# A change to a kernel

A Trainium2 kernel in raw Bass. Each change is traced through the code before it is run; then its result is given, and at the end why.

## The inputs

The reference program's inputs, by name, type and shape:

~~~text
L0_attn_hidden_states: float32 [4, 2048, 256]
L0_attn_in_proj_w: float32 [1024, 256]
L0_attn_conv_w: float32 [512, 4]
L0_attn_conv_b: float32 [512]
L0_attn_x_proj_w: float32 [96, 512]
L0_attn_dt_proj_w: float32 [512, 64]
L0_attn_dt_proj_b: float32 [512]
L0_attn_A_log: float32 [512, 16]
L0_attn_D_param: float32 [512]
L0_attn_out_proj_w: float32 [256, 512]
L0_ffn_wqkv: float32 [2, 256, 1536]
L0_ffn_q_scale: float32 [2, 64]
L0_ffn_k_scale: float32 [2, 64]
L0_ffn_wo: float32 [2, 512, 256]
L0_ffn_ln_g: float32 [2, 256]
L0_ffn_ln_b: float32 [2, 256]
L0_ffn_w1: float32 [2, 256, 1364]
L0_ffn_b1: float32 [2, 1364]
L0_ffn_w2: float32 [2, 682, 256]
L0_ffn_b2: float32 [2, 256]
L1_attn_Wq: float32 [256, 256]
L1_attn_bq: float32 [256]
L1_attn_Wk: float32 [256, 256]
L1_attn_bk: float32 [256]
L1_attn_Wv: float32 [256, 256]
L1_attn_bv: float32 [256]
L1_attn_gamma: float32 [256]
L1_attn_beta: float32 [256]
L1_ffn_gate_w: float32 [64, 256]
L1_ffn_gate_b: float32 [64]
L1_ffn_w1: float32 [64, 176, 256]
L1_ffn_w2: float32 [64, 256, 176]
L1_ffn_w3: float32 [64, 176, 256]
L1_ffn_ws1: float32 [352, 256]
L1_ffn_ws2: float32 [256, 352]
L1_ffn_ws3: float32 [352, 256]
~~~

## The kernel

This version passes the check below. Parts that the changes do not touch are left out, as marked.

~~~python
from contextlib import ExitStack
import numpy as np
import concourse.bass as bass
from concourse import mybir
from concourse.alu_op_type import AluOpType as ALU
F32 = mybir.dt.float32
BF16 = mybir.dt.bfloat16
I32 = mybir.dt.int32
ACT = mybir.ActivationFunctionType
AX = mybir.AxisListType
P = 128
B, L, D = 4, 2048, 256
T = B * L
NT = T // P
WPB = L // P
CH = 512
CT = CH // P
NC = T // CH
# ... lines 19 to 23 left out
HID = int(D * 4 * 2 / 3)
# ... lines 25 to 30 left out
SLOTS = 70
NS = 5
DI, NST, WC, R = 512, 16, 4, 64
Q = DI // P
CPB = L // CH
# ... lines 36 to 46 left out
BJ = -(-HID // NJ)
# ... lines 48 to 54 left out
def program(nc, A, out, book):
# ... lines 56 to 65 left out
    def rows(stage, slot, n, shift=0):
        at = (stage * SLOTS + slot) * P + shift
        return xs[at:at + n, :]
# ... lines 69 to 91 left out
    def sb(name, shape, dt=F32):
        return ctx.enter_context(nc.sbuf_tensor(name + tag, shape, dt))
    def ps(name, cols):
        return ctx.enter_context(nc.psum_tensor(name + tag, [P, cols], F32))
    def sem(name):
        return nc.alloc_semaphore(name + tag)
    return sb, ps, sem
def setup(nc, ctx, A, rows, tabs, ident, identb, mhalf, zrow):
    sb, ps, sem = allocators(nc, ctx)
# ... lines 101 to 104 left out
        sem(n) for n in ("id0", "zrow", "tab_load", "ltab", "zeros", "tabs"))
    s_id1 = sem("id1")
    with nc.Block() as block:
# ... lines 108 to 112 left out
            pool.memset(identb[:], 0.0).then_inc(s_id0, 1)
            pool.wait_ge(s_id0, 1)
            for m in (ident, identb):
                pool.affine_select(out=m[:], in_=m[:], compare_op=ALU.not_equal, fill=1.0, base=0,
                                   pattern=[[-1, P]], channel_multiplier=1).then_inc(s_id1, 1)
        @block.vector
        def _(dve):
            dve.wait_ge(s_load, 16 * (1 + 6 * NL))
            for l in range(NL):
                dve.tensor_tensor(out=ltab[:, l], in0=base[:], in1=fac[:, l:l + 1, :].to_broadcast([P, WPB, 4 * DK]),
                                  op=ALU.mult).then_inc(s_ltab, 1)
        @block.sync
        def _(sp):
            sp.dma_start(base[:], A["c_rotary"].rearrange("w p c -> p w c")).then_inc(s_load, 16)
            for l in range(NL):
                for q, nm in enumerate(("L0_ffn_q_scale", "L0_ffn_k_scale")):
                    s = A[nm][l:l + 1, :]
                    o = 2 * q * DK
                    for dst, src in ((o, s), (o + DK, s[:, HK:DK]), (o + DK + HK, s[:, 0:HK])):
                        n = src.shape[1]
                        sp.dma_start(fac[:, l, dst:dst + n], src.to_broadcast([P, n])).then_inc(s_load, 16)
            sp.wait_ge(s_zrow, 1)
            for s in range(NS - 1):
                for b in range(B):
                    sp.dma_start(rows(s, tile_slot(b * WPB), 1, -1), zrow[0:1, :]).then_inc(s_zeros, 16)
            for l in range(NL):
                sp.wait_ge(s_ltab, l + 1)
                sp.dma_start(tabs[l * L:(l + 1) * L, :].rearrange("(w p) c -> p w c", p=P),
                             ltab[:, l]).then_inc(s_tabs, 16)
            sp.wait_ge(s_zeros, 16 * (NS - 1) * B)
            sp.wait_ge(s_tabs, 16 * NL)
def mamba(nc, ctx, A, rows, x_in, ssm_out, ident, mhalf):
    sb, ps, sem = allocators(nc, ctx)
    NG, BANKS, STEPS = 4, 4, Q * 4
    TILES = STEPS * 4
    dl_d = nc.dram_tensor("delta_rows", [2, DI, CH], F32).ap()
    du_d = nc.dram_tensor("drive_rows", [2, DI, CH], F32).ap()
    bc_d = nc.dram_tensor("bc_rows", [2, 2 * NST, CH], F32).ap()
    w_in = sb("w_in", [P, DH, 2 * DI])
    w_xp = sb("w_xp", [P, Q, R + 2 * NST])
    w_dt = sb("w_dt", [R, DI])
    w_out = sb("w_out", [P, Q, D])
    cw = sb("cw", [P, Q, WC])
    cb, dtb, dpar = (sb(n, [P, Q]) for n in ("cb", "dtb", "dpar"))
    am = sb("am", [P, Q, 4, NG])
    skipw = sb("skipw", [P, Q, P])
    taps = sb("taps", [P, Q, WC, P])
    fold = sb("fold", [P, 32])
    one = sb("one", [P, 1])
    xin = sb("xin", [P, CT, D])
    nst, nmv, nrs, nnb = sb("nst", [P, CT, 6]), sb("nmv", [P, CT, 2]), sb("nrs", [P, CT]), sb("nnb", [P, CT])
    xT = sb("mxT", [P, DH, CH])
# ... lines 165 to 174 stand in the diff
    p_acc = ps("p_acc", CH)
    p_f = [ps(f"p_f{k}", CH) for k in range(3)]
    s_win, s_w, s_x, s_sxn, s_st, s_bw = (sem("m_" + n) for n in ("win", "weights", "x", "sxn", "st", "bw"))
    s_rep, s_bcr = ([sem(f"m_{n}{k}") for k in range(2)] for n in ("rep", "bcr"))
    s_dw = [sem(f"m_dw{q}") for q in range(Q)]
    s_one, s_aexp, s_aneg, s_skipw, s_fold, s_taps = (
        sem("m_" + n) for n in ("one", "aexp", "aneg", "skipw", "fold", "taps"))
    s_nst, s_nmv, s_nva, s_nrs, s_nnb, s_nrm = (sem("m_" + n) for n in ("nst", "nmv", "nva", "nrs", "nnb", "nrm"))
    s_tr, s_inx, s_inz, s_xp, s_dt, s_ac, s_op = (sem("m_" + n) for n in ("tr", "inx", "inz", "xp", "dt", "ac", "op"))
# ... lines 184 to 193 stand in the diff
            def turn(f):
                pe.wait_ge(s_nrm, f + 1)
                for h, k in ((0, 2), (1, 0)):
                    if f > 0:
                        pe.wait_ge(s_zr, 4 * (f - 1) + 2 + h)
                    for j in range(CT):
                        ins = pe.transpose(p_f[k][:, j * P:(j + 1) * P], xin[:, j, h * P:(h + 1) * P], ident[:])
                ins.then_inc(s_tr, 1)
            def project(k, o, done):
                for h in range(DH):
                    ins = pe.matmul(p_f[k][:], w_in[:, h, o:o + P], xT[:, h], start=(h == 0), stop=(h == DH - 1))
                ins.then_inc(done, 1)
            def in_x(f, q):
                if q == 0:
                    pe.wait_ge(s_xT, f + 1)
                    if f > 0:
                        pe.wait_ge(s_zr, 4 * f)
                elif q == 3:
                    pe.wait_ge(s_xr, 4 * f + 1)
                project((q + 1) % 3, q * P, s_inx)
            def convolve(f, q):
                if q < 3:
                    pe.wait_ge(s_xr, 4 * f + q + 2)
                else:
                    pe.wait_ge(s_u, 4 * f + 1)
                for i in range(WC):
                    ins = pe.matmul(p_f[(q + 2) % 3][:], taps[:, q, i], xr[:, q, i:i + CH], start=(i == 0),
                                    stop=(i == WC - 1))
                ins.then_inc(s_cv, 1)
# ... lines 223 to 229 stand in the diff
                    pe.wait_ge(s_xd, f + 1)
                elif q == 3:
                    pe.wait_ge(s_rl, 4 * f + 1)
                pe.matmul(p_f[(q + 1) % 3][:], w_dt[:, q * P:(q + 1) * P], xd[0:R, :], start=True,
                          stop=True).then_inc(s_dt, 1)
            def out_proj(e, j):
                half = j // 2
                if j == 0:
                    pe.wait_ge(s_yz, 4 * e + 4)
                if j % 2 == 0:
                    if e + 2 < NC:
                        pe.wait_ge(s_rl, 4 * (e + 2) + 2 + half)
                    elif e + 2 == NC:
                        pe.wait_ge(s_zr, 4 * (NC - 1) + 2 + half)
                    else:
                        pe.wait_ge(s_so, 2 * e)
                for q in range(Q):
                    ins = pe.matmul(p_f[2 - 2 * half][:, (j % 2) * D:(j % 2 + 1) * D],
                                    sz[e % 2][:, q, j * P:(j + 1) * P], w_out[:, q, :], start=(q == 0), stop=(q == Q - 1))
                ins.then_inc(s_op, 1)
            def in_z(f, q):
                if q == 0:
                    pe.wait_ge(s_rl, 4 * f + 4)
                elif q == 3:
                    pe.wait_ge(s_zr, 4 * f + 1)
                elif f > 1:
                    pe.wait_ge(s_so, 2 * (f - 2) + q)
                else:
                    pe.wait_ge(s_rl, 4 * f + 1 + q)
                project((q + 1) % 3, DI + q * P, s_inz)
            def front(c, n):
                if n in (8, 9, 10, 11) and c > 0:
                    out_proj(c - 1, n - 8)
                f = c + 2 if n > 13 else c + 1
                if f < 0 or f >= NC:
                    return
                if n == 0:
                    in_x(f, 2)
                    in_x(f, 3)
                elif n in (1, 2, 3, 4):
                    convolve(f, n - 1)
                elif n == 5:
                    x_proj(f)
                elif n in (6, 7):
                    dt_proj(f, 2 * n - 12)
                    dt_proj(f, 2 * n - 11)
                elif n in (11, 12):
                    in_z(f, n - 11)
                elif n == 13:
                    in_z(f, 2)
                    in_z(f, 3)
                elif n == 14:
                    turn(f)
                elif n == 15:
                    in_x(f, 0)
                    in_x(f, 1)
            def add_states(c, q, g):
                s = (c * Q + q) * NG + g
# ... lines 288 to 295 stand in the diff
                ins.then_inc(s_ac, 1)
            pe.wait_ge(s_win, 16)
            for c in (-2, -1):
                if c == -1:
                    pe.wait_ge(s_w, 16 * WLOADS)
                    pe.wait_ge(s_taps, 1)
                for n in range(STEPS):
                    front(c, n)
            pe.wait_ge(s_skipw, 1)
            pe.wait_ge(s_fold, 1)
            for c in range(NC):
                for n in range(STEPS):
                    front(c, n)
                    add_states(c, n // NG, n % NG)
            for j in range(4):
                out_proj(NC - 1, j)
        @block.scalar
        def _(act):
            def norm(f):
                act.wait_ge(s_nnb, f + 1)
                for j in range(CT):
                    ins = act.activation(xin[:, j], xin[:, j], ACT.Identity, bias=nnb[:, j:j + 1],
                                         scale=nrs[:, j:j + 1])
                ins.then_inc(s_nrm, 1)
            def turn(f):
                if f > 0:
                    act.wait_ge(s_inz, 4 * f)
                act.wait_ge(s_tr, f + 1)
                act.activation(xT[:, 0], p_f[2][:], ACT.Copy)
                act.activation(xT[:, 1], p_f[0][:], ACT.Copy).then_inc(s_xT, 1)
            def in_x(f, q):
                if q == 0:
                    act.wait_ge(s_carry, f + 1)
                act.wait_ge(s_inx, 4 * f + q + 1)
                act.activation(xr[:, q, WC - 1:], p_f[(q + 1) % 3][:], ACT.Copy).then_inc(s_xr, 1)
            def in_z(f, q):
                if q == 0 and f > 1:
                    act.wait_ge(s_op, 4 * (f - 1))
# ... lines 334 to 345 stand in the diff
                act.activation(sz[c % 2][:], sz[c % 2][:], ACT.Silu).then_inc(s_sz, 1)
                act.preload_act_table_set("natural_log_exp_and_others")
            def x_proj(f):
                if f > 0:
                    act.wait_ge(s_dt, 4 * f)
                    act.wait_ge(s_bw, 16 * f)
                act.wait_ge(s_xp, f + 1)
                act.activation(xd[:], p_f[0][0:96, :], ACT.Copy).then_inc(s_xd, 1)
            def dt_proj(f, q):
                if f > 0:
                    act.wait_ge(s_dw[q], 32 * f)
                act.wait_ge(s_dt, 4 * f + q + 1)
                act.activation(ee[:, q], p_f[(q + 1) % 3][:], ACT.Abs, bias=dtb[:, q:q + 1])
                act.activation(dl[:, q], p_f[(q + 1) % 3][:], ACT.Relu, bias=dtb[:, q:q + 1]).then_inc(s_rl, 1)
            def softplus(f, half):
                m, e = 2 * f + half + 1, ee[:, 2 * half:2 * half + 2]
                act.wait_ge(s_rl, 4 * f + 2 * half + 2)
                act.activation(e, e, ACT.Exp, scale=-1.0).then_inc(s_ea, 1)
                act.wait_ge(s_ea, m)
                act.activation(e, e, ACT.Ln, bias=one[:]).then_inc(s_ln, 1)
            def out_proj(e, half):
                if half == 0 and e > 0:
                    act.wait_ge(s_st, 16 * e)
                act.wait_ge(s_op, 4 * e + 2 * half + 2)
                act.activation(so[:, 2 * half:2 * half + 2].rearrange("p j d -> p (j d)"), p_f[2 - 2 * half][:],
                               ACT.Copy).then_inc(s_so, 1)
            def front(c, n):
                if n == 2 and c >= 0:
                    silu_z(c)
                if n in (10, 12) and c > 0:
                    out_proj(c - 1, (n - 10) // 2)
                if n == 13 and c + 2 < NC:
                    norm(c + 2)
                f = c + 2 if n > 14 else c + 1
                if f < 0 or f >= NC:
                    return
                if n in (0, 1):
                    in_x(f, 2 * n)
                    in_x(f, 2 * n + 1)
                elif n in (3, 5):
                    silu_u(f, (n - 3) // 2)
                elif n == 6:
                    x_proj(f)
                elif n == 7:
                    dt_proj(f, 0)
                    dt_proj(f, 1)
                elif n == 8:
                    softplus(f, 0)
                    dt_proj(f, 2)
                elif n == 9:
                    dt_proj(f, 3)
                elif n == 10:
                    softplus(f, 1)
                elif n in (12, 13):
                    in_z(f, n - 12)
                elif n == 14:
                    in_z(f, 2)
                    in_z(f, 3)
# ... lines 404 to 413 stand in the diff
                if g == 0:
                    act.wait_ge(s_rep[use % 2], 128 * (use // 2 + 1))
                for j in range(4):
                    i = (use * NG + g) * 4 + j
                    if i >= BANKS:
                        save_last(i - BANKS)
                    act.activation(p_h[:, (i % BANKS) * CH:(i % BANKS + 1) * CH], dlrep[use % 2][:, j], ACT.Exp,
                                   scale=am[:, q, j, g:g + 1]).then_inc(s_ex, 1)
            for n in range(STEPS):
                front(-2, n)
            act.wait_ge(s_w, 16 * WLOADS)
            act.wait_ge(s_one, 1)
            for n in range(STEPS):
                front(-1, n)
                if n == 6:
                    act.activation(am[:], am[:], ACT.Exp).then_inc(s_aexp, 1)
            act.wait_ge(s_aneg, 1)
            for c in range(NC):
                for n in range(STEPS):
                    decay(c, n // NG, n % NG)
                    front(c, n)
            out_proj(NC - 1, 0)
            out_proj(NC - 1, 1)
        @block.vector
        def _(dve):
            def stats(c):
                dve.wait_ge(s_x, 16 * (c + 1))
                for j in range(CT):
                    ins = dve.bn_stats(nst[:, j], xin[:, j])
                ins.then_inc(s_nst, 1)
                dve.wait_ge(s_nst, c + 1)
                for j in range(CT):
                    ins = dve.bn_aggr(nmv[:, j], nst[:, j])
                ins.then_inc(s_nmv, 1)
                dve.wait_ge(s_nmv, c + 1)
                dve.tensor_scalar(nnb[:], nmv[:, :, 0], -1.0, None, ALU.mult)
                dve.tensor_scalar(nrs[:], nmv[:, :, 1], 1e-5, None, ALU.add).then_inc(s_nva, 1)
            def scan(i):
# ... lines 452 to 470 stand in the diff
                                  in1=crep[c % 2][:, s % NG], op=ALU.mult).then_inc(s_hc, 1)
            def gate(c, q):
                dve.wait_ge(s_sz, c + 1)
                dve.wait_ge(s_ac, (c * Q + q + 1) * NG)
                dve.tensor_tensor(out=sz[c % 2][:, q], in0=p_acc[:], in1=sz[c % 2][:, q], op=ALU.mult).then_inc(s_yz, 1)
            dve.memset(one[:], 1.0).then_inc(s_one, 1)
            stats(0)
            dve.wait_ge(s_w, 16 * WLOADS)
            for q in range(Q):
                for i in range(WC):
                    ins = dve.tensor_scalar(taps[:, q, i], ident[:], cw[:, q, i:i + 1], None, ALU.mult)
            ins.then_inc(s_taps, 1)
            stats(1)
            dve.tensor_reduce(fold[:], ident[:].rearrange("p (a m) -> p m a", a=4), AX.X, ALU.add).then_inc(s_fold, 1)
            for q in range(Q):
                ins = dve.tensor_scalar(skipw[:, q], ident[:], dpar[:, q:q + 1], None, ALU.mult)
            ins.then_inc(s_skipw, 1)
            dve.wait_ge(s_aexp, 1)
            dve.tensor_scalar(am[:], am[:], -1.0, None, ALU.mult).then_inc(s_aneg, 1)
            scan(0)
            for c in range(NC):
                for n in range(STEPS):
                    for j in range(4):
# ... lines 494 to 500 stand in the diff
                    if n == 5 and c + 2 < NC:
                        stats(c + 2)
            gate(NC - 1, Q - 1)
        @block.gpsimd
        def _(pool):
            def rstd(c):
                pool.wait_ge(s_nva, c + 1)
                pool.tensor_tensor(out=nrs[:], in0=nrs[:], in1=mhalf[:, 0:CT], op=ALU.pow).then_inc(s_nrs, 1)
                pool.wait_ge(s_nrs, c + 1)
                pool.tensor_tensor(out=nnb[:], in0=nnb[:], in1=nrs[:], op=ALU.mult).then_inc(s_nnb, 1)
            def carry(f):
                if f > 0:
                    pool.wait_ge(s_cv, 4 * f)
                if f % CPB == 0:
                    pool.memset(xr[:, :, 0:WC - 1], 0.0).then_inc(s_carry, 1)
# ... lines 516 to 526 stand in the diff
                if g == 0:
                    pool.wait_ge(s_rep[use % 2], 128 * (use // 2 + 1))
                if g == 0 and q == 0:
                    pool.wait_ge(s_bcr[c % 2], 128 * (c // 2 + 1))
                if s > 1:
                    pool.wait_ge(s_sc, 4 * (s - 1))
                pool.tensor_tensor(out=db[s % 2][:], in0=durep[use % 2][:],
                                   in1=brep[c % 2][:, g:g + 1, :].to_broadcast([P, 4, CH]),
                                   op=ALU.mult).then_inc(s_db, 1)
            carry(0)
            rstd(0)
            rstd(1)
# ... lines 539 to 552 stand in the diff
                if c > 0:
                    sp.wait_ge(s_tr, c)
                    sp.wait_ge(s_sxn, 16 * c)
                sp.dma_start(xin[:], tiles(x_in[c * CH:(c + 1) * CH, :])).then_inc(s_x, 16)
            def store_xn(c):
                sp.wait_ge(s_nrm, c + 1)
                sp.dma_start(tiles(rows(0, chunk_slot(c), CH)), xin[:]).then_inc(s_sxn, 16)
            def store_out(e):
                sp.wait_ge(s_so, 2 * e + 2)
                sp.dma_start(tiles(ssm_out[(e + 1) * CH:(e + 2) * CH, :]), so[:]).then_inc(s_st, 16)
            def spread_bc(f):
                k = f % 2
                sp.wait_ge(s_xd, f + 1)
# ... lines 566 to 572 stand in the diff
                        sp.dma_start(dst[32 * a:32 * a + 32].rearrange("p g t -> p (g t)"),
                                     bc_d[k, o + 4 * a:o + 4 * a + 4, :].rearrange("g t -> (g t)").unsqueeze(0)
                                     .to_broadcast([32, NG * CH])).then_inc(s_bcr[k], 16)
            def store_delta(f, q):
                sp.wait_ge(s_sp, 4 * f + q + 1)
                sp.dma_start(dl_d[f % 2, q * P:(q + 1) * P, :], dl[:, q]).then_inc(s_dw[q], 16)
                sp.wait_ge(s_du, 4 * f + q + 1)
                sp.dma_start(du_d[f % 2, q * P:(q + 1) * P, :], du[:, q]).then_inc(s_dw[q], 16)
            def spread_delta(c, q):
                use = c * Q + q
                if use > 1:
                    sp.wait_ge(s_ex, 16 * (use - 1))
                    sp.wait_ge(s_db, NG * (use - 1))
                sp.wait_ge(s_dw[q], 32 * (c + 1))
                for dst, src in ((dlrep, dl_d), (durep, du_d)):
                    for a in range(4):
                        sp.dma_start(dst[use % 2][32 * a:32 * a + 32], src[c % 2, q * P:(q + 1) * P, :].rearrange(
                            "(j p) t -> p j t", p=32)).then_inc(s_rep[use % 2], 16)
            load_x(0)
            sp.dma_start(w_in[:], A["L0_attn_in_proj_w"].rearrange("(c p) n -> p c n", p=P)).then_inc(s_win, 16)
            sp.dma_start(cw[:], A["L0_attn_conv_w"].rearrange("(q p) n -> p q n", p=P)).then_inc(s_w, 16)
            for dst, nm in ((cb, "L0_attn_conv_b"), (dtb, "L0_attn_dt_proj_b"), (dpar, "L0_attn_D_param")):
                for q in range(Q):
                    sp.dma_start(dst[:, q:q + 1], A[nm].unsqueeze(1)[q * P:(q + 1) * P, :]).then_inc(s_w, 16)
            sp.dma_start(w_xp[:], A["L0_attn_x_proj_w"].rearrange("(q p) n -> p q n", p=P)).then_inc(s_w, 16)
            sp.dma_start(w_dt[:], A["L0_attn_dt_proj_w"]).then_inc(s_w, 16)
            for a in range(4):
                sp.dma_start(am[32 * a:32 * a + 32].rearrange("p q j g -> p (q j) g"),
                             A["L0_attn_A_log"][:, 4 * a:4 * a + 4].rearrange("(r p) g -> p r g", p=32)).then_inc(s_w, 16)
            sp.dma_start(w_out[:], A["L0_attn_out_proj_w"].rearrange("(q p) n -> p q n", p=P)).then_inc(s_w, 16)
            store_xn(0)
            load_x(1)
            spread_bc(0)
            store_xn(1)
            store_delta(0, 0)
            spread_delta(0, 0)
            for q in (1, 2, 3):
                store_delta(0, q)
            for c in range(NC):
                spread_delta(c, 1)
                if c + 2 < NC:
                    load_x(c + 2)
                spread_delta(c, 2)
                if c + 1 < NC:
                    spread_bc(c + 1)
                spread_delta(c, 3)
                if c + 1 < NC:
                    for q in range(Q):
                        store_delta(c + 1, q)
                if c > 0:
                    store_out(c - 1)
                if c + 1 < NC:
                    spread_delta(c + 1, 0)
                if c + 2 < NC:
                    store_xn(c + 2)
            store_out(NC - 1)
            sp.wait_ge(s_sxn, 16 * NC)
            sp.wait_ge(s_st, 16 * NC)
WLOADS = 20
def attention(nc, ctx, A, rows, tabs, l, ident, identb, mhalf, xb_d):
    sb, ps, sem = allocators(nc, ctx, f"_{l}")
    wqkv = sb("wqkv", [P, DH, 3 * INNER])
    wo = sb("wo", [P, INNER // P, D])
    hx = [sb(f"hx{k}", [P, D]) for k in range(2)]
    tab = [sb(f"tab{k}", [P, 4, DK]) for k in range(2)]
    mskb, msk = sb("mskb", [P, 2, 2 * P], BF16), sb("msk", [P, 2, 2 * P])
    res = [sb(f"res{k}", [P, D]) for k in range(2)]
    xo = [sb(f"xo{k}", [P, D]) for k in range(2)]
    hT = sb("hT", [P, DH, P])
    sq = sb("sq", [P, 2 * INNER])
    n2 = [sb(f"n2{k}", [P, 2 * H]) for k in range(2)]
    rn = [sb(f"rn{k}", [P, 2 * H]) for k in range(2)]
    qsc = [sb(f"qsc{u}", [P, H]) for u in range(RING)]
    rc, rsn = sb("rot_cos", [P, 2 * INNER]), sb("rot_sin", [P, 2 * INNER])
    qkT = [sb(f"qkT{u}", [P, 2 * INNER]) for u in range(RING)]
    vv = [sb(f"v{u}", [P, INNER]) for u in range(RING)]
    prob, probT = [sb(f"prob{h}", [P, H // 2, 2 * P]) for h in "AB"], sb("probT", [P, H // 2, 2, P])
    nb = sb("nb", [P, H])
    den = [sb(f"den{k}", [P, H]) for k in range(2)]
    rden = sb("rden", [P, H])
    o_sb, oT = sb("o_sb", [P, INNER]), sb("oT", [P, INNER])
    p_qk, p_v, p_s, p_t, p_o = (ps(n, w) for n, w in (
        ("p_qk", 2 * INNER), ("p_v", INNER), ("p_s", 2 * INNER), ("p_t", 2 * INNER), ("p_o", INNER)))
    ZR = 4
    NZ = NE * CAP // (ZR * P)
    slot_zeros = sb("slot_zeros", [P, ZR * EXT]) if l == 0 else None
    s_w, s_none, s_zeros, s_zeroed = (sem(n) for n in ("a_weights", "a_none", "a_zeros", "a_zeroed"))
    s_hx, s_tab, s_res, s_out = ([sem(f"a_{n}{k}") for k in range(2)] for n in ("hx", "tab", "res", "out"))
    s_hT, s_qk, s_v, s_qkT, s_oT, s_wo = (sem("a_" + n) for n in ("hT", "qk", "v", "qkT", "oT", "wo"))
    s_s, s_nb, s_exp, s_pt, s_pe, s_pa, s_pv = (
        [sem(f"a_{n}{h}") for h in "AB"] for n in ("s", "nb", "exp", "pt", "pe", "pa", "pv"))
    s_mskb, s_msk = sem("a_mskb"), sem("a_msk")
    s_hTe, s_sq, s_ve, s_qkTe, s_oTe = (sem("a_" + n) for n in ("hT_ev", "sq", "v_ev", "qkT_ev", "oT_ev"))
    s_rs, s_n2, s_n2c, s_rden, s_o, s_xo = (sem("a_" + n) for n in ("rs", "n2", "n2c", "rden", "o", "xo"))
    s_rn, s_rot, s_qsc, s_kn = (sem("a_" + n) for n in ("rn", "rot", "qsc", "kn"))
    qk4 = p_qk[:].rearrange("p (a h c) -> p a h c", a=2, h=H)
    rc4 = rc[:].rearrange("p (a h c) -> p a h c", a=2, h=H)
    rs4 = rsn[:].rearrange("p (a h c) -> p a h c", a=2, h=H)
    pf = [x[:].rearrange("p j c -> p (j c)") for x in prob]
    tf = probT[:].rearrange("p j w c -> p (j w c)")
    def head_at(half, j):
        return 4 * half + 2 * (j % 2) + j // 2
    with nc.Block() as block:
        @block.tensor
        def _(pe):
            def turn_in(f):
                pe.wait_ge(s_hx[f % 2], 32 * (f // 2 + 1))
                if f > 0:
                    pe.wait_ge(s_ve, f)
                for c in range(DH):
# ... lines 683 to 706 left out
            def scores(t, half):
# ... lines 708 to 716 left out
                for a in range(2):
                    for w, there in enumerate((qkT[(t - 1) % RING], here)):
                        for g in range(2):
                            c = (2 * half + a) * P
                            at = ((2 * g + a) * 2 + w) * P
                            ins = pe.matmul(p_s[:, at:at + P], here[g * DK:(g + 1) * DK, c:c + P],
                                            there[g * DK:(g + 1) * DK, INNER + c:INNER + c + P],
                                            start=True, stop=True, skip_group_check=True)
# ... lines 725 to 737 left out
            def weighted_values(t, half):
# ... lines 739 to 744 left out
                for j in range(4):
                    h = head_at(half, j)
                    for w, u in enumerate(((t - 1) % RING, t % RING)):
                        ins = pe.matmul(p_o[:, h * DK:(h + 1) * DK], probT[:, j, w, :], vv[u][:, h * DK:(h + 1) * DK],
                                        start=(w == 0), stop=(w == 1), skip_group_check=True)
# ... lines 750 to 788 left out
        def _(act):
            def turn_out(t):
# ... lines 791 to 793 left out
                act.activation(oT[:], p_o[:], ACT.Copy).then_inc(s_oTe, 1)
            def turn_in(f):
# ... lines 796 to 798 left out
                act.activation(hT[:].rearrange("p c t -> p (c t)"), p_v[:, 0:D], ACT.Copy).then_inc(s_hTe, 1)
            def exps(t, half):
# ... lines 801 to 803 left out
                for j in range(4):
                    h = head_at(half, j)
                    ins = act.activation(prob[half][:, j], prob[half][:, j], ACT.Exp, bias=nb[:, h:h + 1], scale=-1.0,
                                         accum_out=den[t % 2][:, h:h + 1])
                ins.then_inc(s_exp[half], 1)
            def turn_prob(t, half):
# ... lines 810 to 814 left out
                act.activation(tf[:, 0:INNER], p_t[:, 0:INNER], ACT.Copy).then_inc(s_pa[half], 1)
            def turn_qk(f):
# ... lines 817 to 819 left out
                act.activation(qkT[f % RING][:], p_qk[:], ACT.Copy).then_inc(s_qkTe, 1)
# ... lines 821 to 825 left out
            def values(f):
# ... lines 827 to 829 left out
                act.activation(vv[f % RING][:], p_v[:], ACT.Copy).then_inc(s_ve, 1)
# ... lines 831 to 953 left out
        def _(sp):
            def load_tile(f):
# ... lines 956 to 962 left out
                at = (l * WPB + f % WPB) * P
                sp.dma_start(tab[k][:].rearrange("p a c -> p (a c)"), tabs[at:at + P, :]).then_inc(s_tab[k], 16)
# ... lines 965 to 986 left out
def gated(nc, ctx, A, rows, l, ident, mhalf):
    sb, ps, sem = allocators(nc, ctx, f"_{l}")
# ... lines 989 to 1007 left out
    with nc.Block() as block:
        @block.sync
        def _(sp):
            def load_h(c):
                if c > 1:
                    sp.wait_ge(s_norm, c - 1)
                for src, cols in ((0, slice(0, P)), (-1, slice(P, D))):
                    sp.dma_start(h[c % 2][:, :, cols],
                                 tiles(rows(2 * l + 1, chunk_slot(c), CH, src)[:, cols])).then_inc(s_h[c % 2], 16)
            sp.dma_start(w1[:], A["L0_ffn_w1"][l].rearrange("(c p) n -> p c n", p=P)).then_inc(s_w, 16)
            b1f = A["L0_ffn_b1"][l].unsqueeze(1)
            for j in range(NJ):
                n = BLK[j]
                sp.dma_start(w2[0:n, j, :], A["L0_ffn_w2"][l, j * BJ:j * BJ + n, :]).then_inc(s_w, 16)
                for q in range(2):
                    at = q * HID + j * BJ
                    sp.dma_start(b1[0:n, q, j:j + 1], b1f[at:at + n, :]).then_inc(s_w, 16)
# ... lines 1025 to 1083 left out
        def _(act):
            act.wait_ge(s_w, 16 * GLOADS)
            for c in range(NC):
                for j in range(NJ):
# ... lines 1088 to 1091 left out
                    act.activation(gg[k][0:n, :], p_g[k][0:n, :], ACT.Gelu, bias=b1[0:n, 1, j:j + 1]).then_inc(s_gelu, 1)
# ... lines 1093 to 1162 left out
def route(nc, ctx, A, rows, x_in, ssm_out, xb_d, x1_d, xn1_d, y_d, kv_d, ident, mhalf, zrow):
    sb, ps, sem = allocators(nc, ctx)
# ... lines 1165 to 1200 left out
    p_h = [ps(f"rp_h{k}", CH) for k in range(2)]
    lg = p_l[:, 0:CT * NE].rearrange("p (j e) -> p j e", j=CT)
    s_w, s_x, s_cs, s_sx1, s_sz, s_kvo, s_y0 = (
        sem("r_" + n) for n in ("weights", "x", "cs", "sx1", "sz", "kvo", "y0"))
    s_sxn, s_disp = ([sem(f"r_{n}{k}") for k in range(2)] for n in ("sxn", "disp"))
    s_tr, s_kp, s_ksum, s_kvsum, s_lg, s_pos, s_sp, s_z = (
# ... lines 1207 to 1210 left out
    s_lsum, s_lrec, s_sc, s_sb, s_m8, s_m6, s_mr, s_mkf, s_mb, s_ms, s_ma = (
# ... lines 1212 to 1217 left out
    with nc.Block() as block:
        @block.sync
        def _(sp):
# ... lines 1221 to 1246 left out
            for c in range(NC):
                u = c % CPB
# ... lines 1249 to 1258 left out
                if u == CPB - 1:
                    b = c // CPB
# ... lines 1261 to 1269 left out
        def _(pe):
# ... lines 1271 to 1296 left out
            def shared(c, j):
# ... lines 1298 to 1300 left out
                for q in range(2):
                    for f in range(DH):
                        ins = pe.matmul(p_h[q][0:n, :], ws13[:, f, q, o:o + n], xT[:, f, :], start=(f == 0),
                                        stop=(f == DH - 1))
                ins.then_inc(s_sp, 1)
# ... lines 1306 to 1314 left out
            def key_sums(c):
                u = c % CPB
                if u == 0 and c > 0:
                    pe.wait_ge(s_kvst, c // CPB)
                pe.wait_ge(s_ka, c + 1)
                for j in range(CT):
                    ins = pe.matmul(p_ks, ones[:], kg[:, j], start=(u == 0 and j == 0), stop=False, skip_group_check=True)
# ... lines 1322 to 1324 left out
                for j in range(CT):
                    for f in range(DH):
                        fs = slice(f * P, (f + 1) * P)
                        ins = pe.matmul(p_kv[:, fs], kr[:, j, fs], vg[:, j, fs], start=False,
                                        stop=(u == CPB - 1 and j == CT - 1 and f == DH - 1), skip_group_check=True)
# ... lines 1330 to 1354 left out
        def _(act):
            def front(f):
                act.wait_ge(s_x, 48 * (f + 1))
                act.activation(f0[:], f0[:], ACT.Silu).then_inc(s_sf, 1)
            def turn(f):
                if f > 0:
                    act.wait_ge(s_lg, f)
                    act.wait_ge(s_kp, 4 * f)
                    act.wait_ge(s_sp, NJS * f)
                act.wait_ge(s_tr, f + 1)
                act.activation(xT[:].rearrange("p f t -> p (f t)"), p_tr[:], ACT.Copy).then_inc(s_xT, 1)
            def keys(c):
# ... lines 1367 to 1369 left out
                for j in range(CT):
                    act.wait_ge(s_kp, 4 * c + j + 1)
                    act.activation(kg[:, j], p_k[j % 2][:, 0:D], ACT.Gelu).then_inc(s_kg, 1)
                    act.activation(vg[:, j], p_k[j % 2][:, D:2 * D], ACT.Copy).then_inc(s_vg, 1)
            def gate_scores(c):
                if c > 0:
                    act.wait_ge(s_sc, c)
                act.wait_ge(s_lsub, c + 1)
                act.activation(lex[:], lsub[:], ACT.Exp).then_inc(s_lex, 1)
            def shared(c, j):
# ... lines 1380 to 1382 left out
                act.wait_ge(s_sp, NJS * c + j + 1)
                act.activation(sg[0:n, :], p_h[0][0:n, :], ACT.Silu).then_inc(s_sg, 1)
            def shared_out(c):
# ... lines 1386 to 1388 left out
                act.activation(zs[:].rearrange("p j d -> p (j d)"), p_tr[:], ACT.Copy).then_inc(s_zs, 1)
# ... lines 1390 to 1402 left out
        def _(dve):
# ... lines 1404 to 1441 left out
            def key_sums(c):
                b = c // CPB
# ... lines 1444 to 1455 left out
            def choose(c):
# ... lines 1457 to 1462 left out
                dve.tensor_tensor(out=xe[k][:, :, D:D + NE], in0=lex[:], in1=each(lrec), op=ALU.mult).then_inc(s_sc, 1)
                dve.wait_ge(s_sc, c + 1)
# ... lines 1465 to 1509 left out
            def shared(c, j):
# ... lines 1511 to 1514 left out
                dve.tensor_tensor(out=sh[0:n, j], in0=p_h[1][0:n, :], in1=sg[0:n, :], op=ALU.mult).then_inc(s_sh, 1)
# ... lines 1516 to 1523 left out
            for c in range(NC):
# ... lines 1525 to 1532 left out
                if c % CPB == CPB - 1:
# ... lines 1534 to 1572 left out
def experts(nc, ctx, A, xb_d, y_d, ident):
    sb, ps, sem = allocators(nc, ctx)
# ... lines 1575 to 1587 left out
    with nc.Block() as block:
# ... lines 1589 to 1632 left out
        def _(act):
            for m in range(0, NE, 2):
                for e in (m, m + 1):
# ... lines 1636 to 1638 left out
                    act.activation(xT[e % 2][:].rearrange("p f t -> p (f t)"), p_t[e % 2][:, 0:D],
                                   ACT.Copy).then_inc(s_xT, 1)
                for e in (m, m + 1):
# ... lines 1642 to 1644 left out
                    act.activation(sg[e % 2][:].rearrange("p b t -> p (b t)"), p_g[e % 2][0:EB, 0:2 * P],
                                   ACT.Silu).then_inc(s_sg, 1)
# ... lines 1647 to 1683 left out
def final(nc, ctx, A, x1_d, xn1_d, y_d, kv_d, out_rows, ident, mhalf):
    sb, ps, sem = allocators(nc, ctx)
    xn, x1, ym = ([sb(f"{n}{k}", [P, CT, D]) for k in range(CPB)] for n in ("fxn", "fx1", "fym"))
# ... lines 1687 to 1702 left out
    s_xn, s_x1, s_ym = ([sem(f"f_{n}{k}") for k in range(CPB)] for n in ("xn", "x1", "ym"))
# ... lines 1704 to 1709 left out
    with nc.Block() as block:
        @block.sync
        def _(sp):
            def loads(f):
                k, rowsf = f % CPB, slice(f * CH, (f + 1) * CH)
                if f >= CPB:
                    sp.wait_ge(s_fin, f - CPB + 1)
# ... lines 1717 to 1729 left out
            for c in range(NC):
                if c % CPB == 0:
                    b = c // CPB
# ... lines 1733 to 1743 left out
        def _(pe):
            def queries(f):
                if f > 0:
                    pe.wait_ge(s_xT, f)
                pe.wait_ge(s_xn[f % CPB], 16 * (f // CPB + 1))
                for h in range(DH):
                    for j in range(CT):
                        ins = pe.transpose(p_tr[:, h * CH + j * P:h * CH + (j + 1) * P],
                                           xn[f % CPB][:, j, h * P:(h + 1) * P], ident[:])
# ... lines 1753 to 1762 left out
            def attend(c):
# ... lines 1764 to 1771 left out
                if c % CPB == 0:
                    pe.wait_ge(s_kv, 16 * (c // CPB + 1))
# ... lines 1774 to 1776 left out
                for j in range(CT):
                    for f in range(DH):
                        at = j * D + f * P
                        ins = pe.matmul(p_o[:, at:at + P], qrT[:, f, j * P:(j + 1) * P], kv[:, f * P:(f + 1) * P],
# ... lines 1781 to 1790 left out
        def _(act):
            def queries(f):
# ... lines 1793 to 1795 left out
                act.activation(xT[:].rearrange("p f t -> p (f t)"), p_tr[:], ACT.Copy).then_inc(s_xT, 1)
# ... lines 1797 to 1800 left out
            def attend(c):
# ... lines 1802 to 1804 left out
                act.activation(qrT[:].rearrange("p f t -> p (f t)"), p_t2[:], ACT.Copy).then_inc(s_qrT, 1)
                act.wait_ge(s_ym[c % CPB], 16 * (c // CPB + 1))
                act.activation(ym[c % CPB][:], ym[c % CPB][:], ACT.Silu).then_inc(s_sy, 1)
# ... lines 1808 to 1813 left out
        def _(dve):
# ... lines 1815 to 1829 left out
            def attend(c):
                s1, u = s1_[c % 2], c % CPB
# ... lines 1832 to 1842 left out
                dve.wait_ge(s_xn[u], 16 * (c // CPB + 1))
# ... lines 1844 to 1878 left out
        def _(pool):
# ... lines 1880 to 1882 left out
            def attend(c):
                s1, u = s1_[c % 2], c % CPB
                if c % CPB == 0:
                    pool.wait_ge(s_kv, 16 * (c // CPB + 1))
# ... lines 1887 to 1893 left out
                pool.wait_ge(s_x1[u], 16 * (c // CPB + 1))
# ... lines 1895 to 1902 left out
    half = np.arange(0, DK, 2, dtype=np.float32)
# ... lines 1904 to 1943 left out
~~~

## The check

Each version is built for the chip and then run in the instruction-level simulator with its race detector on. The run must end, and the outputs must be finite and agree with the reference within bounds. A version can fail by a data race, a semaphore race, a deadlock, NaN or inf, wrong values, a read of memory that it has not written, or a refusal by the build. The simulator fills memory that was never written with NaN and refuses most reads of bytes that still belong to an earlier tile.

## Change 1, to the kernel above

~~~diff
--- before.py
+++ after.py
@@ -165,10 +165,12 @@
     xr = sb("xr", [P, Q, WC - 1 + CH])
     xd = sb("xd", [R + 2 * NST, CH])
     ee, dl, du = (sb(n, [P, Q, CH]) for n in ("ee", "dl", "du"))
-    uu, sz = ([sb(f"{n}{k}", [P, Q, CH]) for k in range(2)] for n in ("uu", "sz"))
+    uu = [sb(f"uu{k}", [P, CH]) for k in range(6)]
+    sz = [sb(f"sz{k}", [P, Q, CH]) for k in range(2)]
     brep, crep = ([sb(f"{n}{k}", [P, NG, CH]) for k in range(2)] for n in ("brep", "crep"))
     dlrep, durep = ([sb(f"{n}{k}", [P, 4, CH]) for k in range(2)] for n in ("dlrep", "durep"))
     db, hh = ([sb(f"{n}{k}", [P, 4, CH]) for k in range(m)] for n, m in (("db", 2), ("hh", 2)))
+    hs = [sb(f"hs{k}", [P, CH]) for k in range(2)]
     hlast = sb("hlast", [P, TILES])
     so = sb("so", [P, CT, D])
     p_h = ps("p_h", BANKS * CH)
@@ -184,10 +186,14 @@
     s_xT, s_xr, s_zr, s_u, s_sz, s_xd, s_rl, s_ea, s_ln, s_hl, s_ex, s_so = (
         sem("m_" + n) for n in ("xT", "xr", "zr", "u", "sz", "xd", "rl", "ea", "ln", "hl", "ex", "so"))
     s_carry, s_cv, s_sc, s_hc, s_yz = (sem("m_" + n) for n in ("carry", "cv", "sc", "hc", "yz"))
-    s_sp, s_du, s_db = (sem("m_" + n) for n in ("sp", "du", "db"))
+    s_sp, s_du, s_db, s_hp = (sem("m_" + n) for n in ("sp", "du", "db", "hp"))
     def kept(i):
         b, at = i // (CPB * TILES), i % (CPB * TILES)
         return b * (CPB - 1) * TILES + at + 1
+    def u_at(c, q):
+        return uu[(c * Q + q) % 6]
+    def weighed(i):
+        return 3 * (i // 4) + i % 4
     with nc.Block() as block:
         @block.tensor
         def _(pe):
@@ -223,7 +229,7 @@
             def x_proj(f):
                 pe.wait_ge(s_u, 4 * f + 4)
                 for q in range(Q):
-                    ins = pe.matmul(p_f[0][0:96, :], w_xp[:, q, :], uu[f % 2][:, q], start=(q == 0), stop=(q == Q - 1))
+                    ins = pe.matmul(p_f[0][0:96, :], w_xp[:, q, :], u_at(f, q)[:], start=(q == 0), stop=(q == Q - 1))
                 ins.then_inc(s_xp, 1)
             def dt_proj(f, q):
                 if q == 0:
@@ -288,8 +294,9 @@
                 if g == 0:
                     if s > 0:
                         pe.wait_ge(s_yz, c * Q + q)
-                    pe.matmul(p_acc[:], skipw[:, q], uu[c % 2][:, q], start=True, stop=False, skip_group_check=True)
-                pe.wait_ge(s_hc, 4 * s + 4)
+                    pe.matmul(p_acc[:], skipw[:, q], u_at(c, q)[:], start=True, stop=False, skip_group_check=True)
+                pe.wait_ge(s_hc, 3 * s + 3)
+                pe.wait_ge(s_hp, s + 1)
                 for j in range(4):
                     ins = pe.matmul(p_acc[32 * j:32 * j + 32, :], fold[:], hh[s % 2][:, j], start=False,
                                     stop=(g == NG - 1), skip_group_check=True)
@@ -334,12 +341,13 @@
                 act.wait_ge(s_inz, 4 * f + q + 1)
                 act.activation(sz[f % 2][:, q], p_f[(q + 1) % 3][:], ACT.Copy).then_inc(s_zr, 1)
             def silu_u(f, half):
-                if half == 0 and f > 1:
-                    act.wait_ge(s_ac, ((f - 2) * Q + 3) * NG + 1)
-                    act.wait_ge(s_du, 4 * (f - 1))
                 for q in (2 * half, 2 * half + 1):
+                    old = f * Q + q - 6
+                    if old >= 0:
+                        act.wait_ge(s_ac, old * NG + 1)
+                        act.wait_ge(s_du, old + 1)
                     act.wait_ge(s_cv, 4 * f + q + 1)
-                    act.activation(uu[f % 2][:, q], p_f[(q + 2) % 3][:], ACT.Silu, bias=cb[:, q:q + 1]).then_inc(s_u, 1)
+                    act.activation(u_at(f, q)[:], p_f[(q + 2) % 3][:], ACT.Silu, bias=cb[:, q:q + 1]).then_inc(s_u, 1)
                 act.preload_act_table_set("natural_log_exp_and_others")
             def silu_z(c):
                 act.wait_ge(s_zr, 4 * c + 4)
@@ -404,10 +412,14 @@
                 elif n == 15:
                     turn(f)
             def save_last(i):
-                act.wait_ge(s_hc, i + 1)
+                if i % 4 == 0:
+                    act.wait_ge(s_sc, i + 1)
+                    src = hs[i // 4 % 2][:, CH - 1:CH]
+                else:
+                    act.wait_ge(s_hc, weighed(i))
+                    src = p_h[:, (i % BANKS + 1) * CH - 1:(i % BANKS + 1) * CH]
                 if i // TILES % CPB != CPB - 1:
-                    at = (i % BANKS + 1) * CH - 1
-                    act.activation(hlast[:, i % TILES:i % TILES + 1], p_h[:, at:at + 1], ACT.Copy).then_inc(s_hl, 1)
+                    act.activation(hlast[:, i % TILES:i % TILES + 1], src, ACT.Copy).then_inc(s_hl, 1)
                     act.wait_ge(s_hl, kept(i))
             def decay(c, q, g):
                 use = c * Q + q
@@ -452,19 +464,23 @@
                 c, s, j = i // TILES, i // 4, i % 4
                 first = c % CPB == 0
                 bank = p_h[:, (i % BANKS) * CH:(i % BANKS + 1) * CH]
+                state = hs[s % 2][:] if j == 0 else bank
                 if j == 0:
                     dve.wait_ge(s_db, s + 1)
+                    if s > 1:
+                        dve.wait_ge(s_hp, s - 1)
+                        dve.wait_ge(s_hl, kept(i - 8))
                 if not first:
                     dve.wait_ge(s_hl, kept(i - TILES))
                 dve.wait_ge(s_ex, i + 1)
-                dve.tensor_tensor_scan(out=bank, data0=bank, data1=db[s % 2][:, j],
+                dve.tensor_tensor_scan(out=state, data0=bank, data1=db[s % 2][:, j],
                                        initial=0.0 if first else hlast[:, i % TILES:i % TILES + 1], op0=ALU.mult,
                                        op1=ALU.add).then_inc(s_sc, 1)
             def weigh(i):
                 c, s, j = i // TILES, i // 4, i % 4
-                if s % STEPS == 0 and j == 0:
+                if s % STEPS == 0 and j == 1:
                     dve.wait_ge(s_bcr[c % 2], 128 * (c // 2 + 1))
-                if j == 0 and s > 1:
+                if j == 1 and s > 1:
                     dve.wait_ge(s_ac, s - 1)
                 dve.wait_ge(s_sc, i + 1)
                 dve.tensor_tensor(out=hh[s % 2][:, j], in0=p_h[:, (i % BANKS) * CH:(i % BANKS + 1) * CH],
@@ -494,7 +510,8 @@
                         i = (c * STEPS + n) * 4 + j
                         if i + 1 < NC * TILES:
                             scan(i + 1)
-                        weigh(i)
+                        if j > 0:
+                            weigh(i)
                         use = c * Q + n // NG
                         if n % NG == 0 and j == 1 and use > 0:
                             gate((use - 1) // Q, (use - 1) % Q)
@@ -516,11 +533,20 @@
                 else:
                     pool.tensor_copy(xr[:, :, 0:WC - 1], xr[:, :, CH:CH + WC - 1]).then_inc(s_carry, 1)
             def delta(f, q):
-                m = 4 * f + q
                 pool.wait_ge(s_ln, 2 * f + q // 2 + 1)
                 pool.tensor_tensor(out=dl[:, q], in0=dl[:, q], in1=ee[:, q], op=ALU.add).then_inc(s_sp, 1)
-                pool.wait_ge(s_sp, m + 1)
-                pool.tensor_tensor(out=du[:, q], in0=dl[:, q], in1=uu[f % 2][:, q], op=ALU.mult).then_inc(s_du, 1)
+            def weighted(f, q):
+                pool.wait_ge(s_sp, 4 * f + q + 1)
+                pool.tensor_tensor(out=du[:, q], in0=dl[:, q], in1=u_at(f, q)[:], op=ALU.mult).then_inc(s_du, 1)
+            def weigh(s):
+                c = s // STEPS
+                if s % STEPS == 0:
+                    pool.wait_ge(s_bcr[c % 2], 128 * (c // 2 + 1))
+                if s > 1:
+                    pool.wait_ge(s_ac, s - 1)
+                pool.wait_ge(s_sc, 4 * s + 1)
+                pool.tensor_tensor(out=hh[s % 2][:, 0], in0=hs[s % 2][:], in1=crep[c % 2][:, s % NG],
+                                   op=ALU.mult).then_inc(s_hp, 1)
             def drive(c, q, g):
                 use = c * Q + q
                 s = use * NG + g
@@ -539,14 +565,23 @@
             carry(1)
             for q in range(Q):
                 delta(0, q)
+                weighted(0, q)
             for c in range(NC):
                 for n in range(STEPS):
                     drive(c, n // NG, n % NG)
+                    if c + n > 0:
+                        weigh(c * STEPS + n - 1)
+                    if n == 6 and c + 2 < NC:
+                        carry(c + 2)
                     if n == 8 and c + 2 < NC:
                         rstd(c + 2)
-                        carry(c + 2)
-                    if n in (9, 10, 11, 12) and c + 1 < NC:
-                        delta(c + 1, n - 9)
+                    if n in (9, 11, 13, 15) and c + 1 < NC:
+                        delta(c + 1, n // 2 - 4)
+                    if n in (10, 12, 14) and c + 1 < NC:
+                        weighted(c + 1, n // 2 - 5)
+                    if n == 0 and c > 0:
+                        weighted(c, 3)
+            weigh(NC * STEPS - 1)
         @block.sync
         def _(sp):
             def load_x(c):
@@ -566,7 +601,8 @@
                 sp.dma_start(bc_d[k], xd[R:96, :]).then_inc(s_bw, 16)
                 if f > 1:
                     sp.wait_ge(s_db, STEPS * (f - 1))
-                    sp.wait_ge(s_hc, TILES * (f - 1))
+                    sp.wait_ge(s_hc, 3 * STEPS * (f - 1))
+                    sp.wait_ge(s_hp, STEPS * (f - 1))
                 sp.wait_ge(s_bw, 16 * (f + 1))
                 for a in range(4):
                     for o, dst in ((0, brep[k]), (NST, crep[k])):
~~~

### Trace

1. Hunks in order.
- Allocation: `uu` goes from two `[P, Q, CH]` buffers to six `[P, CH]`; `hs` adds two `[P, CH]`.
- Names: semaphore `s_hp`, helpers `u_at` and `weighed`.
- `x_proj` and the skip matmul read `u_at`; `add_states` waits on `s_hc` 3s+3 and `s_hp` s+1.
- `silu_u`: waits per ring slot on `s_ac` and `s_du`.
- `save_last`: for i%4==0 it reads `hs`, otherwise a PSUM bank, with new waits.
- `scan`: j==0 writes `hs`, with waits on `s_hp` and `s_hl`.
- Vector `weigh`: only j>0.
- Pool: `delta` is split into `delta` and `weighted`; a pool `weigh` is added; `carry` moves to n==6; the loop is reordered.
- `spread_bc`: reuse waits on `s_hc` and `s_hp`.

2. Constants. Q=4, NG=4, STEPS=16, TILES=64, CPB=4, NC=16. Space: old `uu` took 2·4·512·4 = 16384 bytes per partition. The new one takes 6·2048 = 12288, and `hs` takes 4096. The net change is 0, so there is no space question.

3. The ring of six. `silu_u(f)` at ACT n=3 and n=5 with f=c+1 has old = 4c+q-2. For c=1, q=3 this is old=5, needing `s_ac` 21 and `s_du` 6. `s_ac` 21 comes from step s=20, which is c=1, n=4. PE issues `add_states` for n=4 before the `x_proj` of n=5, which needs this silu. The ACT decays through n=5 are issued before this front, so the exps are available. `x_proj` for the old tile precedes that skip matmul on PE, where the Trainium skill says matmuls complete in program order. The pool reader is covered by `s_du`. The ring's reuse closes.

4. Counts of the split weigh. For step s, DVE adds 3 to `s_hc` (j=1,2,3) and pool adds 1 to `s_hp`. `weighed(5)` = 3+1 = 4, which is the fourth `s_hc` increment, from i=5. `add_states` at s=1 waits for 6 and 2, matching. `hh[s % 2]` is guarded by `s_ac` s-1 at DVE j==1 and in pool `weigh`. `spread_bc(2)` waits for 48 and 16, which are chunk 0's totals. These close.

5. Bank 0 and `hs`. `scan(0)` reads bank 0 and writes `hs0`. ACT rewrites bank 0 for i=4 after `save_last(0)`, whose `act.wait_ge(s_sc, i + 1)` covers the only DVE reader. Pool reads only `hs`, `crep` and `hh`, all SBUF, so the skill's ban on GpSimd touching PSUM is kept. `scan(8)` rewrites `hs0` after `s_hp` 1 and `s_hl` kept(0)=1, covering the pool reader and the ACT reader.

6. Does `kept(i - 8)` hold in the last chunk of a batch? `save_last` increments `s_hl` only under `if i // TILES % CPB != CPB - 1`. Tiles 0..191 increment, giving 192; tiles 192..255 do not. `scan(200)` has s=50, j=0 and waits for kept(192) = 0+192+1 = 193. The 193rd increment would come from `save_last(256)`, whose `act.wait_ge(s_sc, i + 1)` needs `s_sc` 257, so `scan(256)`. That scan follows `scan(200)` on the same strict-FIFO VectorE queue. This is a cycle, certain if chunk 3 is reached.

7. Pool order at a chunk boundary. In iteration c=0: n=9 `delta(1,0)`, n=10 `weighted(1,0)`, n=11 `delta(1,1)`, n=12 `weighted(1,1)`, n=13 `delta(1,2)`, n=14 `weighted(1,2)`, n=15 `delta(1,3)`. `weighted(1,3)` is left for `if n == 0 and c > 0: weighted(c, 3)`, which comes after `drive(1,0,0)` and pool `weigh(15)` in iteration c=1.

8. What does `drive(1,0,0)` need? use=4, g=0: `pool.wait_ge(s_rep[use % 2], 128 * (use // 2 + 1))` is `s_rep[0]` 384. Each spread issues 8 DMAs of 16 = 128. Uses 0 and 2 give 256; the last 128 must come from `spread_delta(1, 0)`.

9. When does SP reach `spread_delta(1, 0)`? In iteration c=0 SP runs `spread_delta(0,1)`, `load_x(2)`, `spread_delta(0,2)`, `spread_bc(1)`, `spread_delta(0,3)`, then `store_delta(1, q)` for q=0..3, and only then `spread_delta(c + 1, 0)`. `store_delta(1,3)` contains `sp.wait_ge(s_du, 4 * f + q + 1)`, which is 8.

10. Who raises `s_du` to 8? The startup loop gives 4 through `weighted(0, q)`. Steps n=10, 12, 14 give 5, 6, 7. The eighth is `weighted(1,3)` itself, behind `drive(1,0,0)` on the pool. `s_du` is incremented nowhere else. So SP waits for `s_du` 8 before issuing the DMAs behind `s_rep[0]` 384, while the pool waits for `s_rep[0]` 384 before the instruction that makes `s_du` 8. The wait holds its own instruction stream and `weighted` cannot pass it. The cycle has no other exit.

11. Is the startup case safe? Chunk 0's `weighted(0,3)` runs before any drive, so `store_delta(0,3)` passes and chunk 0 proceeds. Pool `weigh(n-1)` follows `drive(n)` at each step. `drive` at s>1 waits for `s_sc` 4(s-1), and the scans of step s-1 need only `hs` released by weigh s-3, already issued. No earlier stall appears there.

12. Does `carry(2)` at n==6 race? It waits for `s_cv` 8, from `convolve(1,3)` at PE n=4. That convolve wants `s_u` 5, from ACT n=3, so progress is free. `xr` is next written by ACT `in_x(2,0)` after `s_carry` 3. This closes.

13. Weighing. No race or unwritten read was found in chunk 0. The first fault met is the SP/pool cycle entering chunk 1 (steps 7 to 10), independent of timing. The `s_hl` 193 cycle of step 6 lies behind it, in chunk 3. Both are hangs, so the forecast is a deadlock, with the pool at `s_rep[0]` 384 and SP at `s_du` 8.

Verdict before the run: it deadlocks (chance of passing: 2 in 100).

### Result

The version deadlocked.

~~~text
DeadlockException: Deadlock detected!
simulate(): machine quiescent with 5 timeline(s) still parked — deadlock:
  Core 0: PL waits for SP, SP waits for PL.
  Core 0: PL is stuck at I-14012 (EventSemaphore, just before kernel.py:559): m_rep0 (Sem106) is 256 and must be >= 384. SP I-15738 (DMACopy, kernel.py:625) would add 16, but comes 2 instructions after I-15734, where SP is stuck; 239 more instructions would add to it.
  Core 0: SP is stuck at I-15734 (DMACopy, kernel.py:616): m_du (Sem151) is 7 and must be >= 8. PL I-14018 (TensorTensor, kernel.py:540) would add 1, but comes 4 instructions after I-14012, where PL is stuck; 56 more instructions would add to it.
  Core 0: PE is stuck at I-383 (EventSemaphore, just before kernel.py:301): m_hc (Sem148) is 47 and must be >= 48. DVE I-8432 (TensorTensor, kernel.py:486) would add 1, but comes 3 instructions after I-8428, where DVE is stuck; 720 more instructions would add to it.
  Core 0: ACT is stuck at I-3537 (EventSemaphore, just before kernel.py:422): m_rep0 (Sem106) is 256 and must be >= 384. SP I-15738 (DMACopy, kernel.py:625) would add 16, but comes 2 instructions after I-15734, where SP is stuck; 239 more instructions would add to it.
  Core 0: DVE is stuck at I-8428 (EventSemaphore, just before kernel.py:476): m_db (Sem152) is 16 and must be >= 17. PL I-14013 (TensorTensor, kernel.py:559) would add 1, but comes 1 instruction after I-14012, where PL is stuck; 239 more instructions would add to it.
~~~

## Trying a fix

Steps 7 to 10 found it: the pool's m_rep0 wait for 384 precedes `weighted(1, 3)`, which alone lifts m_du from 7 to SP's 8. That product must precede the drive. Step 6's unreachable m_hl 193, not yet met, needs its wait confined to tiles that `save_last` counts.

~~~diff
--- before.py
+++ after.py
@@ -470,5 +470,6 @@
                     if s > 1:
                         dve.wait_ge(s_hp, s - 1)
-                        dve.wait_ge(s_hl, kept(i - 8))
+                        if (i - 8) // TILES % CPB != CPB - 1:
+                            dve.wait_ge(s_hl, kept(i - 8))
                 if not first:
                     dve.wait_ge(s_hl, kept(i - TILES))
@@ -569,4 +570,6 @@
             for c in range(NC):
                 for n in range(STEPS):
+                    if n == 0 and c > 0:
+                        weighted(c, 3)
                     drive(c, n // NG, n % NG)
                     if c + n > 0:
@@ -580,6 +583,4 @@
                     if n in (10, 12, 14) and c + 1 < NC:
                         weighted(c + 1, n // 2 - 5)
-                    if n == 0 and c > 0:
-                        weighted(c, 3)
             weigh(NC * STEPS - 1)
         @block.sync
~~~

`weighted(c, 3)` now waits only for `delta(c, 3)`, issued at n 15, so SP can reach `spread_delta(c, 0)`. The guarded `s_hl` wait skips only tiles whose state ACT never copies; the pool reader stays covered by `s_hp`. Counts and space are unchanged. The remaining risk is a later fault in chunks that the first run never reached; the ring, `s_hc` and `s_hp` totals recount cleanly, so a pass is likely. Chance of passing: 88 in 100.

The patched version passed the check.

The run confirms that the patched version ends with correct values; it was not run on a chip. The patch cures both hangs and keeps the split: only `weighted(c, 3)` moves, so `drive(c, 0, 0)` now queues behind it. Issuing that product at n = 15, after its `delta`, would also do. The product need not precede the drive if SP instead issues `spread_delta(c + 1, 0)` before `store_delta(c + 1, 3)`; by the printed waits that breaks the cycle too. No run tested the move or the `s_hl` guard alone.

## Why change 1 failed

The rule comes from the code and the message: each stream stops at an unmet wait, and every increment that would meet it lies behind the other stream's wait. Before the change, `delta` formed sum and product together at n = 9 to 12, ahead of the next chunk's drive. The second rule: a wait must not ask for a count that only work behind it can raise, as `kept(i - 8)` does for a tile that `save_last` skips; `scan` had only the `kept(i - TILES)` wait under `if not first`, whose tiles all count.

The debugging page of the Trainium skill lists unsatisfiable semaphore waits as a cause of hangs, so a chip would hang too.

The trace in hindsight. The forecast was right. Steps 7 to 10 decided it.

Step 5, "Pool reads only `hs`, `crep` and `hh`": the pool `weigh` reads `hs` and `crep` and writes `hh`; all are SBUF.

Step 11, "the scans of step s-1 need only `hs` released by weigh s-3": `s_sc` at 4(s-1) covers scans through step s-2, which need `s_hp` s-3, so weigh s-4, besides `s_db`, `s_ex` and `s_hl`. Its conclusion for chunk 0 stands, since the failing run reached the entry to chunk 1.

Step 6's second hang recounts correctly: `scan(200)` waits for 193 with 192 available. The failing run stopped before it, so the hang was never seen; the patched version removes it with the guard `(i - 8) // TILES % CPB != CPB - 1`.

To carry over. When work on one queue is moved behind a wait, check every in-order consumer on other queues: if one must pass the moved increment before issuing what that wait needs, the two hang. When a wait is added on a counter that some iterations skip, count it in a skipped iteration.
